# A change to a kernel

A Trainium2 kernel in raw Bass. Each change is traced through the code before it is run; then its result is given, and at the end why.

## The inputs

The reference program's inputs, by name, type and shape:

~~~text
x: float32 [16, 256, 128]
ctx_512: float32 [16, 64, 64]
L0_attn_qkv_w: float32 [128, 384]
L0_attn_qkv_b: float32 [384]
L0_attn_out_w: float32 [128, 128]
L0_attn_out_b: float32 [128]
L0_xattn_Wk: float32 [128, 128]
L0_xattn_bk: float32 [128]
L0_xattn_Wq: float32 [128, 128]
L0_xattn_bq: float32 [128]
L0_xattn_Wv: float32 [128, 128]
L0_xattn_bv: float32 [128]
L0_xattn_Wck: float32 [64, 128]
L0_xattn_bck: float32 [128]
L0_xattn_Wcq: float32 [128, 128]
L0_xattn_bcq: float32 [128]
L0_xattn_Wcv: float32 [64, 128]
L0_xattn_bcv: float32 [128]
L0_xattn_Wp: float32 [128, 128]
L0_xattn_bp: float32 [128]
L0_ffn_gate_w: float32 [128, 4]
L0_ffn_gate_b: float32 [4]
L0_ffn_dp_w1: float32 [128, 64]
L0_ffn_dp_b1: float32 [64]
L0_ffn_dp_w2: float32 [64, 1]
L0_ffn_dp_b2: float32 [1]
L0_ffn_ew1: float32 [4, 128, 256]
L0_ffn_eb1: float32 [4, 256]
L0_ffn_ew2: float32 [4, 256, 128]
L0_ffn_eb2: float32 [4, 128]
L1_attn_Wqkv: float32 [384, 128]
L1_attn_bqkv: float32 [384]
L1_attn_Wgate: float32 [128, 128]
L1_attn_bgate: float32 [128]
L1_attn_Wout: float32 [128, 128]
L1_attn_bout: float32 [128]
L1_attn_pos_bias: float32 [68, 16]
L1_attn_offsets: int32 [68]
L1_xattn_Wq: float32 [128, 128]
L1_xattn_Wkv: float32 [256, 64]
L1_xattn_Wo: float32 [128, 128]
L1_ffn_Wg: float32 [128, 8]
L1_ffn_gamma: float32 [8, 128]
L1_ffn_beta: float32 [8, 128]
L1_ffn_W1: float32 [8, 128, 512]
L1_ffn_b1: float32 [8, 512]
L1_ffn_W2: float32 [8, 512, 128]
L1_ffn_b2: float32 [8, 128]
L2_attn_Wqkv_w: float32 [384, 128]
L2_attn_Wqkv_b: float32 [384]
L2_attn_out_w: float32 [128, 128]
L2_attn_out_b: float32 [128]
L2_xattn_Wq: float32 [128, 128]
L2_xattn_bq: float32 [128]
L2_xattn_Wk: float32 [64, 128]
L2_xattn_bk: float32 [128]
L2_xattn_Wv: float32 [64, 128]
L2_xattn_bv: float32 [128]
L2_xattn_Wo: float32 [128, 128]
L2_xattn_bo: float32 [128]
L2_ffn_g1: float32 [128]
L2_ffn_w_qkv: float32 [128, 384]
L2_ffn_w_o: float32 [128, 128]
L2_ffn_g2: float32 [128]
L2_ffn_w_router: float32 [128, 8]
L2_ffn_w1: float32 [8, 128, 256]
L2_ffn_w2: float32 [8, 256, 128]
L3_attn_w_qkv: float32 [384, 128]
L3_attn_w_proj: float32 [128, 128]
L3_attn_b_proj: float32 [128]
L3_xattn_Wq: float32 [128, 1024]
L3_xattn_Wk: float32 [64, 1024]
L3_xattn_Wv: float32 [64, 1024]
L3_xattn_Wo: float32 [1024, 128]
L3_xattn_bo: float32 [128]
L3_ffn_keys: float32 [16, 128]
L3_ffn_w1: float32 [16, 512, 128]
L3_ffn_b1: float32 [16, 512]
L3_ffn_w2: float32 [16, 128, 512]
L3_ffn_b2: float32 [16, 128]
L3_ffn_rw: float32 [16, 128]
L3_ffn_rb: float32 [16]
~~~

## The kernel

This version passes the check below. Parts that the changes do not touch are left out, as marked.

~~~python
import concourse.bass as bass
from concourse import mybir
from contextlib import ExitStack
import numpy as np
F32 = mybir.dt.float32
BF16 = mybir.dt.bfloat16
I32 = mybir.dt.int32
ALU = mybir.AluOpType
ACT = mybir.ActivationFunctionType
AX = mybir.AxisListType
NCH = 8
STOP = 13
# ... lines 13 to 17 left out
class Count:
    def __init__(self, sem):
        self.sem, self.total = sem, 0
class Ev:
    def __init__(self, count, n, unit=1):
        self.sem, self.base, self.n, self.unit = count.sem, count.total, n, unit
        count.total += n * unit
    def at(self, i):
        assert 0 <= i < self.n, (i, self.n)
        return self.sem, self.base + (i + 1) * self.unit
    def inc(self):
        return self.sem, 1
# ... lines 30 to 32 left out
    def at(self, i):
        return self.slots[i % len(self.slots)].at(i // len(self.slots))
    def inc(self, i):
        return self.slots[i % len(self.slots)].sem, 16
# ... lines 37 to 39 left out
    def inc(self):
        self.n += 1
        return self.sem, 1
    def now(self):
        return self.sem, self.n
class Chip:
    def __init__(self, nc, A, ctx):
# ... lines 47 to 51 left out
        self.PS = ctx.enter_context(nc.psum_tensor("ps", [128, 8, 512], F32))
        self.WB = sb("WB", [128, 4352])
        self.idf = sb("idf", [128, 128])
# ... lines 55 to 73 left out
        self.PT = sb("PT", [128, 4, 1024])
# ... lines 75 to 93 left out
    def sb(self, name, shape, dt=F32):
        return self.ctx.enter_context(self.nc.sbuf_tensor(name, shape, dt))
    def sem(self, name):
        return self.ctx.enter_context(self.nc.semaphore(name))
    def count(self, name):
# ... lines 99 to 101 left out
    def ev(self, name, n, unit=1):
        return Ev(self.count(name), n, unit)
    def landings(self, name, ring, n, per):
        return DmaEv([self.count(f"{name}{i}") for i in range(ring)], n, per)
    def xt(self, c):
        return self.XT[:, 512 * c:512 * c + 512]
    def xc(self, c):
# ... lines 109 to 116 left out
class Weights:
    def __init__(self, K, half, names, whole=False):
        self.K, self.names, self.ap = K, names, {}
# ... lines 120 to 122 left out
        for key, name in names:
            ap = K.A[name]
            if key in ("vb", "ob", "cvb") or name == "L1a_bg":
# ... lines 126 to 134 left out
        self.at = self.landed.at(0)
# ... lines 136 to 140 left out
def head_weights(K, half, pre, extra=()):
# ... lines 142 to 144 left out
class Begin:
    def __init__(self, K):
        self.K = K
# ... lines 148 to 150 left out
    def sp(self, e):
        K, A = self.K, self.K.A
        s = self.const.sem
        e.dma_start(K.idf[:, :], A["c_ident"]).then_inc(s, 16)
# ... lines 155 to 170 left out
    def dve(self, e):
        K = self.K
# ... lines 173 to 178 left out
        e.tensor_copy(K.idb[:, :], K.idf[:, :]).then_inc(*self.set.inc())
    def done(self, e):
        for ev in (self.const, self.inputs, self.set):
            e.wait_ge(*ev.at(0))
class Tail:
    def __init__(self, K, kind, W, g=None, turned=True, bank=7, out=None):
        self.K, self.kind, self.W, self.g, self.turn, self.bank = K, kind, W, g, turned, bank
# ... lines 186 to 195 left out
        self.turned = K.ev("x_turned", 8 * turned)
        self.xt = K.ev("xt_ready", 8 * turned)
    def done(self, e):
        e.wait_ge(*self.x.at(7))
        if self.turn:
            e.wait_ge(*self.xt.at(7))
    def pool_bias(self, e, c):
        x = self.K.xc(c)
# ... lines 204 to 211 left out
        self.K.pj = self.rr.at(c)
    def dve_residual(self, e, c):
        K = self.K
# ... lines 215 to 222 left out
        e.tensor_tensor(rr[:, :, :], K.PS[:, self.bank, :].rearrange("p (a b) -> p a b", a=4), K.xc(c), ALU.add
# ... lines 224 to 227 left out
    def rows(self, c):
        K = self.K
        return K.xc(c) if self.kind == "own" else K.RR[c % 2 if self.kind == "ln" else 0]
# ... lines 231 to 233 left out
        K, n, rr = self.K, self.norm(c), self.rows(c)
# ... lines 235 to 243 left out
        K = self.K
# ... lines 245 to 249 left out
        K, n = self.K, self.norm(c, second)
# ... lines 251 to 256 left out
        K, n = self.K, self.norm(c)
# ... lines 258 to 263 left out
    def pool_square(self, e, c):
        K = self.K
        rr = K.RR[0][:, :, :]
        if c > 0:
            e.wait_ge(*self.turned.at(c - 1))
        if self.kind == "keep":
            e.wait_ge(*self.rr.at(c))
            e.tensor_tensor(K.xc(c), K.xc(c), rr, ALU.add).then_inc(*self.x.inc())
            src = rr
        else:
            e.wait_ge(*self.x.at(c))
            src = K.xc(c)
        e.tensor_tensor(K.RR[1][:, :, :], src, src, ALU.mult).then_inc(*self.square.inc())
    def dve_mean_square(self, e, c):
        K, n = self.K, self.norm(c, True)
# ... lines 279 to 285 left out
        K, n = self.K, self.norm(c, True)
# ... lines 287 to 291 left out
    def pe_turn(self, e, c):
        K = self.K
        pj = K.pj_take(e)
        e.wait_ge(*(self.x if self.kind in ("ln", "own") else self.scaled).at(c))
        for i in range(4):
            src = K.X[:, 4 * c + i, :] if self.kind in ("ln", "own") else K.RR[1][:, i, :]
            k = e.transpose(pj[:, 128 * i:128 * i + 128], src, K.idf[:, :])
        k.then_inc(*self.turned.inc())
        K.pj = self.xt.at(c)
    def act_turn(self, e, c):
        K = self.K
        e.wait_ge(*self.turned.at(c))
# ... lines 304 to 342 left out
class Heads:
# ... lines 344 to 353 left out
    def at(self, g, off):
        return self.unit_at.get(g - off)
# ... lines 356 to 358 left out
    def advance(self):
        if not self.stopped:
            self.stopped = next(self.steps, None) == "big" and self.late
# ... lines 362 to 408 left out
    def split_events(self, n, per):
        K = self.K
# ... lines 411 to 414 left out
        self.stacked = K.landings("stacked", 3, n, 12)
    def act_hi(self, e, n, src, ready, parts=128):
        K = self.K
# ... lines 418 to 424 left out
        K = self.K
# ... lines 426 to 448 left out
        K = self.K
# ... lines 450 to 465 left out
        K = self.K
# ... lines 467 to 471 left out
        K.pj = self.mt.at(n)
    def act_mt(self, e, n):
        K = self.K
# ... lines 475 to 485 left out
        K = self.K
# ... lines 487 to 490 left out
    def pe_tvt(self, e, f, last):
        K = self.K
        pj = K.pj_take(e)
        e.wait_ge(*self.tv.at(f))
        for qt in range(2):
            for g in range(2):
                k = e.transpose(pj[:, 256 * qt + 128 * g:256 * qt + 128 * g + 128],
                                K.TV[:, 256 * g + 128 * qt:256 * g + 128 * qt + 128], K.idf[:, :])
        k.then_inc(*self.tvt.inc())
        K.pj = last
    def dve_normalise(self, e, f, oo, half):
        K = self.K
# ... lines 503 to 515 left out
        K = self.K
# ... lines 517 to 527 left out
    def pe_oot(self, e, i, oo, ready, done):
        K = self.K
        pj = K.pj_take(e)
        e.wait_ge(*ready)
        for qt in range(2):
            k = e.transpose(pj[:, 128 * qt:128 * qt + 128], oo[:, qt, :], K.idf[:, :])
        k.then_inc(*self.oot.inc())
        K.pj = done
    def act_ot(self, e, u):
        K = self.K
# ... lines 538 to 544 left out
        K = self.K
# ... lines 546 to 558 left out
        K = self.K
# ... lines 560 to 565 left out
        K = self.K
# ... lines 567 to 577 left out
    def act_exp(self, e, x, n, free, ready):
        K = self.K
        e.wait_ge(*ready)
        if free is not None:
            e.wait_ge(*free)
        st = K.PS[:, 2 + 2 * (x % 2):4 + 2 * (x % 2), 0:n]
        e.activation(K.PT[:, x % 4, 0:2 * n].rearrange("p (a k) -> p a k", a=2), st, ACT.Exp, bias=0.0, scale=RS8
                     ).then_inc(*self.exp.inc())
    def pe_cross_pv(self, e, x, f, b, half):
        K = self.K
        if half == 0 and f > 0:
            e.wait_ge(*self.tv.at(f - 1))
        e.wait_ge(*self.exp.at(x))
        for i in range(4):
            k = e.matmul(K.PS[32 * i:32 * i + 18, 6, 256 * half:256 * half + 256], K.VB[:, b, 4 * half + i, :],
                         K.PT[:, x % 4, 256 * i:256 * i + 256], start=True, stop=True)
        k.then_inc(*self.pv.inc())
class CrossSetup:
    def __init__(self, K, st, W, second):
        self.K, self.st, self.W = K, st, W
        self.second = second
        self.kone = K.ev("kc_ones", 1, 16)
        self.vzero = K.ev("vb_zero", 1)
        self.vone = K.ev("vb_ones", 1)
        self.kp = K.ev("kc_proj", 2)
        self.kf = K.ev("kc_flat", 2)
# ... lines 604 to 611 stand in the diff
        e.wait_ge(*self.kone.at(0))
        e.wait_ge(*self.vone.at(0))
        e.wait_ge(*(self.va if self.W["cvb"] is None else self.vd).at(3))
    def pe(self, e):
        K, W = self.K, self.W
        for n in range(2):
            pj = K.pj_take(e)
            e.matmul(pj.rearrange("p (a b) -> p a b", a=8), W["ck"],
                     K.CT[:, 512 * n:512 * n + 512].rearrange("p (a b) -> p a b", a=8),
                     start=True, stop=True).then_inc(*self.kp.inc())
            K.pj = self.kf.at(n)
            yield
        yield
        yield "big"
        for r in range(4):
            pj = K.pj_take(e)
            for i in range(4):
                b = 4 * r + i
                for h in range(2):
                    k = e.matmul(pj[64 * h:64 * h + 64, 128 * i + 64 * h:128 * i + 64 * h + 64], K.CT[:, 64 * b:64 * b + 64],
                                 W["cv"][:, 64 * h:64 * h + 64], start=True, stop=True)
            k.then_inc(*self.vp.inc())
            K.pj = (self.va if W["cvb"] is None else self.vd).at(r)
            yield
    def act_flat(self, e, n):
        K, W = self.K, self.W
# ... lines 638 to 643 left out
    def act(self, e):
        K, W, st = self.K, self.W, self.st
# ... lines 646 to 654 left out
        yield "big"
        if W["cvb"] is None:
            e.wait_ge(*self.vzero.at(0))
        for r in range(4):
            if W["cvb"] is None:
# ... lines 660 to 662 left out
                e.activation(K.VB[64:128, 4 * r:4 * r + 4, :, 9:17], v[64:128, :, 8:16, :], ACT.Copy, bias=0.0, scale=1.0
                             ).then_inc(*self.va.inc())
# ... lines 665 to 673 left out
    def dve(self, e):
        K, W, st = self.K, self.W, self.st
        yield "big"
# ... lines 677 to 683 left out
        for r in range(4):
            if W["cvb"] is not None:
                b3 = W["cvb"].rearrange("p (q k) -> p q k", k=8)
# ... lines 687 to 691 left out
                k.then_inc(*self.vd.inc())
# ... lines 693 to 709 left out
    def sp(self, e):
        K = self.K
# ... lines 712 to 719 left out
        yield "big"
# ... lines 721 to 723 left out
class SelfAttention(Heads):
    LE, MBT, CMBT, TV, GATE = 12, 9, 11, (5, 9, 11), 8
    def __init__(self, K, prev, W, mode, rope=False, reps=1, gate=False, cross=False, kind="ln", g=None, lead=0, ring=0, again=False):
        self.K, self.prev, self.W, self.mode, self.rope = K, prev, W, mode, rope
# ... lines 728 to 740 left out
        self.OUT, self.TURN = self.OOS + 1, 6 if cross or gate else 5
        self.Q, self.KP, self.V = (-30, -20, -13) if cross else (-29, -20, -19) if rope else (-29, -27, -19) if gate else (-29, -24, -19)
        self.QSTK, self.KSTK = (-26, -17) if cross else (-26, -21) if reps > 1 else (-20, -14)
        self.stack_slots = 3 if reps > 1 else 6
        self.plan(units, start, L, start[-1] + self.OUT + 12)
        self.base = {b // 2: start[u] for u, (b, r) in enumerate(units) if r == 0 and b % 2 == 0}
        self.first_at = {s: c for c, s in self.base.items()}
        self.last = {b // 2: u for u, (b, r) in enumerate(units) if r == reps - 1 and b % 2 == 1}
        self.out_at = {start[u] + self.OUT: c for c, u in self.last.items()}
        self.setup = CrossSetup(K, self, W, 20) if cross else None
        self.plan_splits()
        nu = len(units)
        self.nx, self.np = 8 + 2 * cross, 4 + 2 * cross
        self.nf, self.nm = 2 + cross, 1 + cross
        self.rope_tables = (W["rc"], W["rs"]) if rope else None
        self.mask = W["mask"].bitcast(BF16) if mode == "add" else None
        self.mrow = 50 if mode == "add" else 48
        self.rows_in = K.ev("mask_rows_in", 1, 16 * 24) if mode == "add" else None
        self.ones_in = K.ev("ks_ones_in", 1, 16 * 6) if again else None
        nff = len(self.ff_splits) - 2 * cross
        self.proj = K.ev("proj", 2 * nff if rope else nff)
        self.took = K.ev("proj_took", 2 * nff if rope else 0)
# ... lines 763 to 769 stand in the diff
        self.negmax = K.ev("negmax", nu * self.nm)
        self.mbt = K.ev("mb_turned", nu * self.nm)
        self.mt = K.ev("mt", nu * self.nm)
        self.shift = K.landings("shift", 2, nu, 2)
        self.xshift = K.landings("xshift", 2, nu * cross, 1)
        self.st = K.ev("scores", nu * self.nx)
        self.exp = K.ev("exp", nu * self.nx)
        self.biased = K.ev("scores_biased", nu * self.nx if mode == "bias" else 0)
        self.pv = K.ev("pv", nu * self.np)
        self.tv = K.ev("tv", nu * self.nf)
        self.tvt = K.ev("tv_turned", nu * self.nf)
        self.nrm = K.ev("normalised", nu * self.nf)
        self.gmm, self.gadd = K.ev("gate_mm", 16 * gate), K.ev("gate_add", 16 * gate)
        self.gexp, self.gate_ok = K.ev("gate_exp", 16 * gate), K.ev("gate_ready", 16 * gate)
        self.oo = K.ev("oo_ready", nu if gate or cross else 0)
        self.oot = K.ev("oo_turned", nu)
        self.ot = K.ev("ot", nu)
        self.tail = Tail(K, kind, W, g)
        self.tail.turn_off = 9 if kind == "keep" else self.TURN
        self.bias = BiasSetup(K, self, W) if mode == "bias" else None
    def plan_splits(self):
        rows = []
        if self.cross:
# ... lines 793 to 808 left out
    def done(self, e):
        self.tail.done(e)
# ... lines 811 to 831 left out
        K, W, m = self.K, self.W, self.ff_of[n]
# ... lines 833 to 840 left out
        K.pj = self.took.at(i) if self.rope else self.ff_at(m)
    def act_proj(self, e, n, kind, key):
        K, W, m = self.K, self.W, self.ff_of[n]
# ... lines 844 to 854 left out
        K, W, m = self.K, self.W, self.ff_of[n]
# ... lines 856 to 866 left out
        K, m = self.K, self.ff_of[n]
# ... lines 868 to 883 left out
        K = self.K
# ... lines 885 to 903 left out
        K, s = self.K, self.rows_in.sem
# ... lines 905 to 916 left out
        K = self.K
# ... lines 918 to 922 left out
        K = self.K
# ... lines 924 to 930 left out
        K = self.K
# ... lines 932 to 937 left out
    def pe_values(self, e, c):
        K = self.K
# ... lines 940 to 944 left out
        K.pj = (self.vact if self.W["vb"] is None else self.vdve).at(c)
# ... lines 946 to 950 left out
    def act_values(self, e, c):
        K = self.K
        e.wait_ge(*self.vproj.at(c))
        self.values_free(e, c)
        e.activation(K.VA[self.set(c)][:, :, 0:8], K.PS[:, 7, :].rearrange("p (a k) -> p a k", k=8), ACT.Copy, bias=0.0,
                     scale=1.0).then_inc(*self.vact.inc())
    def dve_values(self, e, c):
        K = self.K
# ... lines 959 to 964 left out
        k.then_inc(*self.vdve.inc())
# ... lines 966 to 970 left out
        K, mode = self.K, self.mode
# ... lines 972 to 991 left out
        K, mode = self.K, self.mode
# ... lines 993 to 1008 left out
        K = self.K
# ... lines 1010 to 1027 left out
        K, mode = self.K, self.mode
# ... lines 1029 to 1046 left out
    def pe_exp_mask(self, e, u, s):
        K, mode = self.K, self.mode
# ... lines 1049 to 1052 left out
        for i in range(2):
            hh = 8 * i + s
            s_ = st[:, i, :]
            if mode == "bias":
                k = e.matmul(s_[:, 256:384], K.idf[:, :], self.bias.KB[:, hh, 0:128], start=False, stop=True)
# ... lines 1058 to 1066 left out
        K = self.K
# ... lines 1068 to 1076 left out
    def pe_pv(self, e, u, j):
        K = self.K
# ... lines 1079 to 1083 left out
        if j == 0 and bb == 0 and self.units[u][1] == 0:
            e.wait_ge(*(self.vact if self.W["vb"] is None else self.vdve).at(c))
        e.wait_ge(*self.exp.at(x + 1))
        g = j % 2
        for kt in range(2):
            for i in range(4):
                lo = 128 if kt == 1 and self.causal else 0
                o = 256 if kt == 1 else 0
                pt = K.PT[:, (x + i // 2) % 4, 0:2 * self.width].rearrange("p (a k) -> p a k", a=2)
# ... lines 1093 to 1097 left out
        K = self.K
# ... lines 1099 to 1103 left out
        K.pj = self.gadd.at(u)
    def dve_gate_bias(self, e, u):
        K = self.K
# ... lines 1107 to 1117 left out
        K = self.K
# ... lines 1119 to 1124 left out
        K = self.K
# ... lines 1126 to 1133 left out
        K = self.K
# ... lines 1135 to 1194 left out
        K, LE = self.K, self.LE
# ... lines 1196 to 1259 left out
        K, LE = self.K, self.LE
# ... lines 1261 to 1301 left out
        K, LE = self.K, self.LE
# ... lines 1303 to 1345 left out
        K, LE = self.K, self.LE
# ... lines 1347 to 1366 left out
        K, LE = self.K, self.LE
# ... lines 1368 to 1387 left out
class BiasSetup:
    def __init__(self, K, st, W):
        self.K, self.W = K, W
# ... lines 1391 to 1393 left out
        sc, sd, se = (K.PT[:, i, :] for i in range(3))
# ... lines 1395 to 1418 left out
        self.turned = K.ev("bias_mirror", 16)
    def sp(self, e):
        K = self.K
# ... lines 1422 to 1431 left out
        K, W, dv = self.K, self.W, self.K.dv
# ... lines 1433 to 1474 left out
    def act(self, e):
        K = self.K
# ... lines 1477 to 1480 left out
        for i in range(16):
            dst = (self.KB if i < 8 else self.QB)[:, 2 * (i % 8):2 * (i % 8) + 2, :]
            e.wait_ge(*self.anti.at(i))
            e.activation(dst, K.PS[:, 7, :].rearrange("p (h k) -> p h k", h=2), ACT.Copy, bias=0.0, scale=1.0
                         ).then_inc(*self.turned.inc())
    def pe(self, e):
        K, W = self.K, self.W
# ... lines 1488 to 1505 left out
        K.pj = self.took.at(2)
        for i in range(16):
# ... lines 1508 to 1512 left out
            K.pj = self.turned.at(i)
        e.wait_ge(*self.turned.at(15))
class CrossAttention(Heads):
    LE = 5
    def __init__(self, K, prev, W, kind="ln", g=None, lead=0, late=False):
        self.K, self.prev, self.W = K, prev, W
# ... lines 1519 to 1533 left out
        self.shift = K.landings("shift", 2, 16, 1)
# ... lines 1535 to 1539 left out
    def done(self, e):
        self.tail.done(e)
# ... lines 1542 to 1548 left out
        K = self.K
# ... lines 1550 to 1553 left out
        K.pj = self.ff.at(c)
    def act_q(self, e, c):
        K = self.K
# ... lines 1557 to 1610 left out
        K, LE = self.K, self.LE
# ... lines 1612 to 1646 left out
        K, LE = self.K, self.LE
# ... lines 1648 to 1674 left out
        K, LE = self.K, self.LE
# ... lines 1676 to 1694 left out
        K = self.K
# ... lines 1696 to 1717 left out
class Gates:
    def __init__(self, K, prev, W, E, kind, top=0):
        self.K, self.prev, self.W, self.E, self.kind = K, prev, W, E, kind
# ... lines 1721 to 1730 left out
        self.hmm, self.hrelu = K.ev("expert_up", 8 * L0), K.ev("expert_h_act", 8 * L0)
        self.zmm = K.ev("expert_down", L0)
# ... lines 1733 to 1742 left out
        self.rows = K.ev("token_rows", 1 if top else 0)
        self.dispatch = Dispatch(K, self, W, E, top) if top else None
        self.MK = K.OT[2][:, 0:32 * E].rearrange("p (t e) -> p t e", e=E) if top else self.RK
    def pe(self, e):
        K, W, E = self.K, self.W, self.E
# ... lines 1748 to 1777 left out
        for c in range(9):
            if c < 8:
                if c >= 2:
                    e.wait_ge(*self.gt_copy.at(c - 2))
                for i in range(4):
                    k = e.transpose(K.PS[0:E, 4 + c % 2, 128 * i:128 * i + 128], self.GW[:, 4 * c + i, :], K.idf[:, :])
# ... lines 1784 to 1792 left out
    def hid(self, c):
        return self.K.PT[0:64, c // 2, 512 * (c % 2):512 * (c % 2) + 512]
    def act(self, e):
        K, W, E = self.K, self.W, self.E
# ... lines 1797 to 1824 left out
    def table(self, r, half):
        K, E = self.K, self.E
        return K.PT[:, 2 * half + r % 2, 0:self.T * E * E].rearrange("p (t x y) -> p t x y", t=self.T, x=E)
    def dve_compare(self, e, r, v):
        E, T = self.E, self.T
# ... lines 1830 to 1846 left out
    def pool(self, e):
        E, T = self.E, self.T
# ... lines 1849 to 1857 left out
    def dve(self, e):
        K, W, E, dv = self.K, self.W, self.E, self.K.dv
# ... lines 1860 to 1911 left out
        for c in range(8):
            e.wait_ge(*self.b2.at(c))
            e.tensor_tensor(K.xc(c), K.xc(c), K.PS[:, 2 + c % 2, :].rearrange("p (a b) -> p a b", a=4), ALU.add
                            ).then_inc(*self.x.inc())
    def dve_entropy(self, e):
        K, dv, z, a, o = self.K, self.K.dv, self.Z, self.ZA, self.ZE
# ... lines 1918 to 1936 left out
    def done(self, e):
        e.wait_ge(*(self.g if self.kind == "L2" else self.x).at(0 if self.kind == "L2" else 7))
class RouterWeights:
    def __init__(self, K, W):
        self.K, self.W = K, W
# ... lines 1942 to 1946 left out
        K, W = self.K, self.W
# ... lines 1948 to 1951 left out
    def pe(self, e):
        e.wait_ge(*self.made.at(0))
        e.matmul(self.K.PS[:, 1, 0:16], self.W["one"], self.sq, start=True, stop=True).then_inc(*self.norms.inc())
        e.wait_ge(*self.row.at(0))
class Dispatch:
    def __init__(self, K, gates, W, E, top):
        self.K, self.gates, self.W, self.E, self.top = K, gates, W, E, top
        self.NB = 16 * top + E - 1
        self.pitch = 1028
        small = K.RR[0][:, :, :].rearrange("p a b -> p (a b)")
        self.IDX = small[:, 0:32 * top].bitcast(I32)
        self.GK = small[:, 128:128 + 32 * top]
        self.EB = small[0:1, 256:256 + 2 * self.NB].bitcast(I32)
        self.PK = K.RR[1][:, :, :].rearrange("p a b -> p (a b)")[:, 0:32 * top].rearrange("p (t k) -> p t k", k=top)
# ... lines 1966 to 1973 left out
    def pe(self, e):
        K, W, n = self.K, self.W, 32 * self.E
# ... lines 1976 to 1979 left out
        e.matmul(pj[:, 0:n], W["one"], mk, start=True, stop=True).then_inc(*self.counted.inc())
        K.pj = self.read.at(0)
    def dve(self, e):
        K, E, dv, top, NB = self.K, self.E, self.K.dv, self.top, self.NB
# ... lines 1984 to 2023 left out
            k = e.tensor_tensor(part, part, self.first[:, h:h + 1, :].to_broadcast([128, 16, E]), ALU.add)
        k.then_inc(*dv.inc())
        e.wait_ge(*dv.now())
        self.pick(e, by_expert(pos), self.PK)
        e.tensor_copy(self.IDX, self.PK.rearrange("p t k -> p (t k)")).then_inc(*self.idx.inc())
        self.pick(e, self.gates.GW, self.GK.rearrange("p (t k) -> p t k", k=top))
        iota = self.W["it"][0:1, 0:NB].rearrange("p (j o) -> p j o", o=1).to_broadcast([1, NB, E])
        for h in range(2):
            e.tensor_tensor(self.hot, cum[0:1, h:h + 1, :].to_broadcast([1, NB, E]), iota, ALU.is_le).then_inc(*dv.inc())
            e.wait_ge(*dv.now())
            e.tensor_reduce(self.ebf[:, NB * h:NB * h + NB], self.hot, axis=AX.X, op=ALU.add).then_inc(*dv.inc())
            e.wait_ge(*dv.now())
        e.tensor_scalar(self.EB, self.ebf, float(E - 1), float(self.pitch), ALU.min, ALU.mult).then_inc(*self.blocks.inc())
    def pick(self, e, values, out):
        dv = self.K.dv
        for k in range(self.top):
            t = self.tmp[3 + k % 2].rearrange("p (t e) -> p t e", e=self.E)
            e.scalar_tensor_tensor(out=t, in0=self.gates.RK, scalar=float(k), in1=values, op0=ALU.is_equal, op1=ALU.mult
                                   ).then_inc(*dv.inc())
            e.wait_ge(*dv.now())
            e.tensor_reduce(out[:, :, k], t, axis=AX.X, op=ALU.add).then_inc(*dv.inc())
        e.wait_ge(*dv.now())
class Capacity:
# ... lines 2047 to 2055 stand in the diff
        self.prev.done(e)
    def pool(self, e):
        self.prev.done(e)
    def pe(self, e):
        K, W = self.K, self.W
        cn = K.RC[0][:, 24:32]
        self.prev.done(e)
        for n in range(31):
            e.wait_ge(*self.count.at(n))
            e.matmul(K.PS[:, n % 2, 0:8], W["one"], cn, start=True, stop=True).then_inc(*self.total.inc())
        e.wait_ge(*self.eq.at(0))
        eq = K.PT[:, 1, 0:256]
        e.matmul(K.PS[:, 2, 0:256], W["triu"], eq, start=True, stop=True)
        e.matmul(K.PS[:, 2, 256:512], W["one"], eq, start=True, stop=True).then_inc(*self.before.inc())
    def dve(self, e):
        K, dv, gv = self.K, self.K.dv, self.gv
        cur = K.RC[0]
        cu, cand, tmp, cn = (cur[:, 8 * i:8 * i + 8] for i in range(4))
        cmp_ = K.PT[:, 0, 0:256].rearrange("p (e t) -> p e t", e=8)
        eqs = K.PT[:, 1, :]
        eq, tot, run, zero = eqs[:, 0:256], eqs[:, 256:512], eqs[:, 512:768], eqs[:, 768:800]
        def b8(v):
            return v.rearrange("p (e o) -> p e o", o=1).to_broadcast([128, 8, 32])
# ... lines 2079 to 2081 left out
        for n, bit in enumerate(range(29, -1, -1)):
# ... lines 2083 to 2087 left out
            e.tensor_reduce(cn, cmp_, axis=AX.X, op=ALU.add).then_inc(*self.count.inc())
            e.wait_ge(*self.total.at(n))
# ... lines 2090 to 2096 left out
        e.tensor_reduce(cn, cmp_, axis=AX.X, op=ALU.add).then_inc(*self.count.inc())
        e.tensor_tensor(eq.rearrange("p (e t) -> p e t", e=8), gv, b8(cu), ALU.is_equal).then_inc(*self.eq.inc())
        e.wait_ge(*self.total.at(30))
        e.tensor_scalar(tmp, K.PS[:, 0, 0:8], -1.0, 160.0, ALU.mult, ALU.add)
        e.wait_ge(*self.before.at(0))
# ... lines 2102 to 2114 left out
        e.tensor_tensor(run, run, eq, ALU.mult).then_inc(*dv.inc())
# ... lines 2116 to 2118 left out
        e.tensor_tensor(gv, gv, cmp_, ALU.mult).then_inc(*self.capped.inc())
        e.wait_ge(*self.capped.at(0))
class XHat:
    def __init__(self, K, prev):
        self.K, self.prev = K, prev
        self.up, self.flat = K.ev("expert_up", 8), K.ev("expert_h_act", 8)
        self.seed, self.root = K.ev("root_seed", 8), K.ev("root", 8)
        self.rows, self.down, self.xt = K.ev("expert_h_dve", 8), K.ev("expert_down", 8), K.ev("xt_ready", 8)
    def done(self, e):
        self.prev.done(e)
        e.wait_ge(*self.xt.at(7))
    def pe(self, e):
        K = self.K
        self.prev.done(e)
        for s in range(11):
            if s < 8:
                if s >= 2:
                    e.wait_ge(*self.flat.at(s - 2))
                for i in range(4):
                    k = e.transpose(K.PS[:, s % 2, 128 * i:128 * i + 128], K.XT[:, 512 * s + 128 * i:512 * s + 128 * i + 128],
                                    K.idf[:, :])
                k.then_inc(*self.up.inc())
            c = s - 3
            if c >= 0:
# ... lines 2143 to 2145 left out
                for i in range(4):
                    k = e.transpose(K.PS[:, 2 + c % 2, 128 * i:128 * i + 128], self.buf(c)[:, i, :], K.idf[:, :])
                k.then_inc(*self.down.inc())
    def buf(self, c):
        return self.K.PT[:, c // 2, 512 * (c % 2):512 * (c % 2) + 512].rearrange("p (a b) -> p a b", a=4)
    def act(self, e):
        K = self.K
# ... lines 2153 to 2163 left out
        K = self.K
# ... lines 2165 to 2187 left out
        K = self.K
# ... lines 2189 to 2194 left out
class Experts:
    def __init__(self, K, prev, W, E, F, names, func, GW, normed=False, last=False):
        self.K, self.prev, self.W, self.E, self.F, self.func = K, prev, W, E, F, func
# ... lines 2198 to 2200 left out
        self.N = 8 * E
# ... lines 2202 to 2204 left out
        self.we = K.landings("expert_in", 3, E, 3 if names[2] else 2)
        self.nx = K.ev("expert_x", self.N if normed else 0)
        self.up = K.ev("expert_up", self.N * self.nh)
        self.ha = K.ev("expert_h_act", self.N * self.na)
        self.hd = K.ev("expert_h_dve", self.N * (self.nh - self.na))
        self.dn = K.ev("expert_down", self.N)
        self.acc = K.ev("expert_acc", self.N)
        self.tail = Tail(K, "own", W, turned=not last)
    def done(self, e):
        self.tail.done(e)
    def load(self, e, x):
        K, F, nh = self.K, self.F, self.nh
# ... lines 2217 to 2231 left out
    def pe(self, e):
        K, nh = self.K, self.nh
        self.prev.done(e)
        for n in range(self.N + 2):
            if n < self.N:
# ... lines 2237 to 2265 left out
    def act(self, e):
        K, nh = self.K, self.nh
        self.prev.done(e)
        for n in range(self.N):
# ... lines 2270 to 2288 left out
    def dve(self, e):
        K, nh, E = self.K, self.nh, self.E
        self.prev.done(e)
        for n in range(self.N + 4):
            if n < self.N:
# ... lines 2294 to 2313 left out
            if 0 <= m < self.N:
# ... lines 2315 to 2321 left out
                                               op0=ALU.mult, op1=ALU.add)
                k.then_inc(*self.acc.inc())
                if x == E - 1:
                    e.wait_ge(*self.acc.at(m))
                    self.tail.dve_moments(e, c)
    def pool(self, e):
        K, W = self.K, self.W
        self.prev.done(e)
        if self.normed:
            for n in range(self.N):
                if n >= 2:
                    e.wait_ge(*self.up.at((n - 2) * self.nh + self.nh - 1))
                x = n // 8
                e.tensor_scalar(K.FF[n % 2][:, :], K.xt(n % 8), W["ga"][:, x:x + 1], W["be"][:, x:x + 1], ALU.mult, ALU.add
                                ).then_inc(*self.nx.inc())
        for c in range(8):
            self.tail.pool_root(e, c)
class ChosenExperts:
    def __init__(self, K, prev, W, D, names, func, last=False):
        self.K, self.prev, self.W, self.D, self.names, self.func, self.last = K, prev, W, D, names, func, last
        self.E, self.top, self.NB, self.TC = D.E, D.top, D.NB, D.pitch
        self.N = 2 * self.NB
        self.table = K.SKB[:, 0:self.E * self.TC]
# ... lines 2345 to 2351 stand in the diff
        self.XS = [K.nc.dram_tensor(f"sorted_rows{h}", (128 * self.NB, 128), F32).ap() for h in range(2)]
        self.YS = [K.nc.dram_tensor(f"sorted_results{h}", (128 * self.NB, 128), F32).ap() for h in range(2)]
        self.zero = K.ev("gap_zero", 1)
# ... lines 2355 to 2361 stand in the diff
        self.yb = K.ev("expert_acc", self.N)
        self.stored = K.landings("block_out", 4, self.N, 1)
        self.gathered = K.landings("gathered", 4, 16 * self.top, 2)
        self.summed = K.ev("gather_sum", 8 * self.top)
        self.tail = Tail(K, "own", W, turned=not last)
    def done(self, e):
        self.tail.done(e)
    def block(self, halves, n):
        j = n % self.NB
        return halves[n // self.NB][128 * j:128 * j + 128, :]
    def pool_zero(self, e):
        e.memset(self.K.TV[:, 0:128], 0.0).then_inc(*self.zero.inc())
    def sp_zero(self, e):
        z = self.K.TV[:, 0:128].rearrange("p (o k) -> p o k", o=1).to_broadcast([128, self.NB, 128])
        e.wait_ge(*self.zero.at(0))
        for h in range(2):
            e.dma_start(self.XS[h].rearrange("(a p) k -> p a k", p=128), z
                        ).then_inc(self.zeroed.sem, 16)
    def sp(self, e):
        K, N = self.K, self.N
        w1, w2, b1 = self.names
        for x in range(self.E):
            t = self.table[:, self.TC * x:self.TC * x + self.TC]
# ... lines 2385 to 2410 stand in the diff
            if c % 4 == 0:
                for m in range(self.NB * (c // 4 + 1) - 4, self.NB * (c // 4 + 1)):
                    e.wait_ge(*self.stored.at(m))
            for j in range(4 * top):
                i, t, k = 4 * top * c + j, 4 * c + j % 4, j // 4
                if i >= 8:
                    e.wait_ge(*self.summed.at((i - 8) // 4))
                q = top * t + k
                e.indirect_dma_start(self.YG[i % 8], None, self.YS[c // 4], bass.IndirectOffsetOnAxis(ap=D.IDX[:, q:q + 1], axis=0)
                                     ).then_inc(*self.gathered.inc(i // 2))
            if c > 0:
                self.tail.pool_root(e, c - 1)
        self.tail.pool_root(e, 7)
    def pe(self, e):
        K, N = self.K, self.N
        self.prev.done(e)
        e.wait_ge(*self.loaded.at(0))
        for n in range(N + 3):
            if n < N:
# ... lines 2430 to 2436 stand in the diff
                e.wait_ge(*self.wt.at(m))
                if m >= 2:
                    e.wait_ge(*self.hidden.at(m - 2))
                for hc in range(4):
                    k = e.matmul(K.PS[:, 2 + m % 2, 128 * hc:128 * hc + 128], self.WT[m % 3][:, 128 * hc:128 * hc + 128],
                                 self.XC[m % 3], start=True, stop=True)
                k.then_inc(*self.up.inc())
            m = n - 3
            if m >= 0:
                e.wait_ge(*self.hidden.at(m))
                if m >= 2:
                    e.wait_ge(*self.yb.at(m - 2))
                for hc in range(4):
                    k = e.matmul(K.PS[:, 4 + m % 2, 0:128], self.HB[m % 3][:, hc, :],
                                 self.WT[m % 3][:, 512 + 128 * hc:640 + 128 * hc], start=hc == 0, stop=hc == 3)
                k.then_inc(*self.dn.inc())
        if not self.last:
            for c in range(8):
                self.tail.pe_turn(e, c)
    def act(self, e):
        K, N = self.K, self.N
        self.prev.done(e)
        for n in range(N + 1):
            if n < N:
# ... lines 2461 to 2477 left out
    def dve_sum(self, e, s):
        K, D, top = self.K, self.D, self.top
        c, k = s // top, s % top
        if k > 0:
            e.wait_ge(*self.summed.at(s - 1))
        for j in range(4):
            i, t = 4 * s + j, 4 * c + j
            e.wait_ge(*self.gathered.at(i // 2))
            q = top * t + k
# ... lines 2487 to 2489 left out
        if k == top - 1:
# ... lines 2491 to 2493 left out
                self.tail.dve_norm(e, c - 1)
    def dve(self, e):
        K, N, NB, TC = self.K, self.N, self.NB, self.TC
        self.prev.done(e)
        e.wait_ge(*self.D.blocks.at(0))
        e.wait_ge(*self.loaded.at(0))
        sums, s = 8 * self.top, 0
        for n in range(N):
            at = e.value_load(self.D.EB[0:1, n:n + 1], min_val=0, max_val=(self.E - 1) * TC)
            if n >= 3:
                e.wait_ge(*self.dn.at(n - 3))
            e.tensor_copy(self.WT[n % 3], self.table[:, bass.ds(at, TC)]).then_inc(*self.wt.inc())
            e.wait_ge(*self.turned.at(n))
            e.tensor_copy(self.XC[n % 3], K.PS[:, n % 2, 0:128]).then_inc(*self.xc.inc())
            if n >= NB + 12 and s < sums // 2 and (n - NB - 12) * (sums // 2) >= s * (NB - 14):
                self.dve_sum(e, s)
                s += 1
        while s < sums:
            self.dve_sum(e, s)
            s += 1
        self.tail.dve_norm(e, 7)
class LinearAttention:
# ... lines 2516 to 2522 stand in the diff
        self.tail = Tail(K, "ln", W)
    def done(self, e):
        self.tail.done(e)
    def parts(self, b):
        kv = self.K.PT[:, b % 4, :]
        return (kv[:, 0:256].rearrange("p (i k) -> p i k", i=2), kv[:, 256:514].rearrange("p (i k) -> p i k", i=2),
                kv[:, 600:744], kv[:, 760:792].rearrange("p (i k) -> p i k", i=2))
    def pe(self, e):
        K, W = self.K, self.W
        self.prev.done(e)
        e.wait_ge(*W.at)
        for s in range(50):
            if s % 4 == 0 and s < 32:
                c = s // 4
                pj = K.pj_take(e)
                e.matmul(pj, W["q"], K.xt(c), start=True, stop=True).then_inc(*self.qmm.inc())
                K.pj = self.q.at(c)
            if s % 2 == 1 and s < 32:
                b = s // 2
                pj = K.pj_take(e)
                for i in range(2):
                    k = e.matmul(pj[:, 256 * i:256 * i + 256], K.XT[:, 256 * b + 128 * i:256 * b + 128 * i + 128], W["kv"],
                                 start=True, stop=True)
                k.then_inc(*self.kvmm.inc())
                K.pj = self.v.at(b)
            if s % 2 == 0 and 0 <= s - 2 < 32:
# ... lines 2549 to 2552 left out
                e.wait_ge(*self.one.at(b))
# ... lines 2554 to 2570 left out
            if s % 2 == 0 and 0 <= s - 6 < 32:
# ... lines 2572 to 2574 left out
                for qt in range(2):
                    k = e.transpose(pj[:, 128 * qt:128 * qt + 128], K.OO[b % 2][:, qt, :], K.idf[:, :])
# ... lines 2577 to 2583 left out
    def act(self, e):
        K = self.K
        self.prev.done(e)
        for s in range(50):
# ... lines 2588 to 2593 left out
            if s % 2 == 1 and s < 32:
# ... lines 2595 to 2597 left out
                e.wait_ge(*self.kvmm.at(b))
# ... lines 2599 to 2613 left out
        K = self.K
# ... lines 2615 to 2646 left out
    def pool(self, e):
        self.prev.done(e)
        e.wait_ge(*self.W.at)
        for s in range(50):
            if s % 2 == 1 and s < 32:
# ... lines 2652 to 2655 left out
                e.memset(vr[:, :, 128:129], 1.0).then_inc(*self.one.inc())
# ... lines 2657 to 2664 left out
        self.ev = ev
    def at(self, c):
        return self.ev.at(4 * c + 3)
class WideCross:
    def __init__(self, K, prev):
        self.K, self.prev = K, prev
# ... lines 2671 to 2673 left out
        self.W = {"ob": S[:, 3072:3200]}
# ... lines 2675 to 2691 left out
    def done(self, e):
        self.tail.done(e)
    def sp_early(self, e):
        K, s = self.K, self.win.sem
# ... lines 2696 to 2706 left out
    def pe_setup(self, e):
        K = self.K
        e.wait_ge(*self.win.at(0))
        for n in range(2):
            for i in range(4):
                k = e.transpose(K.PS[:, n, 128 * i:128 * i + 128], self.wq[:, 512 * n + 128 * i:512 * n + 128 * i + 128],
                                K.idf[:, :])
            k.then_inc(*self.wt.inc())
        for n, w in ((2, self.wk), (3, self.wv)):
            for i in range(8):
                k = e.transpose(K.PS[:, n, 64 * i:64 * i + 64], w[:, 128 * i:128 * i + 128], K.idf[0:64, 0:64])
# ... lines 2718 to 2741 left out
        K = self.K
# ... lines 2743 to 2755 left out
        K = self.K
# ... lines 2757 to 2761 left out
        K.pj = self.g.at(4 * c + j)
    def act_g(self, e, c, j):
        K = self.K
# ... lines 2765 to 2771 left out
        K = self.K
# ... lines 2773 to 2775 left out
        K.pj = self.u.at(4 * c + j)
    def act_u(self, e, c, j):
        K = self.K
# ... lines 2779 to 2786 left out
        K = self.K
# ... lines 2788 to 2796 left out
    def dve_shift(self, e, t):
        K = self.K
# ... lines 2799 to 2805 left out
        e.tensor_tensor(K.PT[:, t % 4, :].rearrange("p (h m) -> p h m", h=16), s,
                        K.M3[t % 2][:, :, 0:1].to_broadcast([128, 16, 64]), ALU.subtract).then_inc(*self.sub.inc())
    def act_exp(self, e, t):
        p = self.K.PT[:, t % 4, :]
        e.wait_ge(*self.sub.at(t))
        e.activation(p, p, ACT.Exp, bias=0.0, scale=0.125).then_inc(*self.exp.inc())
    def dve_normalise(self, e, t):
        K = self.K
        p = K.PT[:, t % 4, :].rearrange("p (h m) -> p h m", h=16)
# ... lines 2815 to 2821 left out
    def pe_turn(self, e, t):
        K = self.K
# ... lines 2824 to 2826 left out
        for i in range(8):
            k = e.transpose(K.PS[:, 4 + i // 4, 128 * (i % 4):128 * (i % 4) + 128], K.PT[:, t % 4, 128 * i:128 * i + 128],
                            K.idf[:, :])
        k.then_inc(*self.t.inc())
    def act_turn(self, e, t):
        K = self.K
# ... lines 2833 to 2838 left out
        K = self.K
# ... lines 2840 to 2901 left out
def program(nc, A, out, stop=STOP):
    ctx = ExitStack()
    with ctx:
        K = Chip(nc, A, ctx)
        W = [head_weights(K, 0, "L0a", [("rc", "rope0_c"), ("rs", "rope0_s")]),
             head_weights(K, 1, "L0x", [("cq", "L0x_wcq"), ("ck", "L0x_wck"), ("cv", "L0x_wcv"),
                                        ("cqb", "L0x_bcq"), ("ckb", "L0x_bck"), ("cvb", "L0x_bcv")]),
# ... lines 2909 to 2915 left out
             head_weights(K, 1, "L2x", [("ck", "L2x_wck"), ("cv", "L2x_wcv"), ("ckb", "L2x_bck"), ("cvb", "L2x_bcv")]),
             head_weights(K, 0, "L2f", [("rc", "rope2_c"), ("rs", "rope2_s")]),
             Weights(K, 1, [("gw", "L2f_gw"), ("tri", "c_tri"), ("triu", "c_triu"), ("one", "c_ones128")]),
             Weights(K, 0, [("q", "L3a_wq"), ("kv", "L3a_wkv"), ("o", "L3a_wo"), ("ob", "L3a_bo")]),
             None,
             Weights(K, 0, [("key", "L3f_key"), ("rw", "L3f_rw"), ("rb", "L3f_rb"), ("tri", "c_tri"), ("b2", "L3f_b2"),
                            ("one", "c_ones128"), ("buf", "c_buf"), ("buf2", "c_buf"), ("triu", "c_triu"),
# ... lines 2923 to 2942 left out
        g12 = Gates(K, s11, W[12], 16, "L3", top=4)
# ... lines 2944 to 2948 left out
        block = ctx.enter_context(nc.Block())
        @block.tensor
# ... lines 2951 to 2954 left out
        @block.scalar
# ... lines 2956 to 2959 left out
        @block.vector
# ... lines 2961 to 2965 left out
        @block.gpsimd
# ... lines 2967 to 2974 left out
        @block.sync
        def _(e):
# ... lines 2977 to 2979 left out
            before = begin
            for n, group in enumerate(groups):
                before.done(e)
# ... lines 2983 to 2995 left out
                before = group[-1]
            y = out.rearrange("b (t p) d -> p (b t) d", p=128)
            for c in range(8):
                e.wait_ge(*before.tail.x.at(c))
                e.dma_start(y[:, 4 * c:4 * c + 4, :], K.xc(c)).then_inc(stored.sem, 16)
# ... lines 3001 to 3004 left out
def _consts():
# ... lines 3006 to 3026 left out
    big = np.float32(-10000.0 * 8 ** 0.5)
    hi = (np.array([big]).view(np.uint32) & np.uint32(0xFFFF0000)).view(np.float32)[0]
    lo = np.float32(big - hi)
    dq = np.where(k[None, :] > k[:, None], 1.0, 0.0)
    dk = dq.T
    one, zer = np.ones((128, 128)), np.zeros((128, 128))
    c["c_addm"] = _bf(np.concatenate([hi * dq, hi * one, hi * dk, lo * dk, hi * one, hi * dk, lo * one, lo * dk], 1))
# ... lines 3034 to 3120 left out
~~~

## The check

Each version is built for the chip and then run in the instruction-level simulator with its race detector on. The run must end, and the outputs must be finite and agree with the reference within bounds. A version can fail by a data race, a semaphore race, a deadlock, NaN or inf, wrong values, a read of memory that it has not written, or a refusal by the build. The simulator fills memory that was never written with NaN and refuses most reads of bytes that still belong to an earlier tile. The race detector takes semaphore waits and drains, with what follows from them, as order. Queue order serves between TensorE's matmuls and transposes, except in the row-tile case below; on another engine it does not order a compute instruction's write after an earlier compute instruction's read, whatever the distance. It also counts as data races, when nothing orders them, two engines on one PSUM bank and 32-partition quadrant, reads included; two matmuls from different row tiles of one tiling mode into one bank and quadrant; and two Pool instructions in which different Q7 cores both read or both write the same 16 partitions, the cores being counted from each operand's start partition. A wait on an engine's compute instruction covers its earlier compute instructions. Most reads of SBUF or PSUM bytes last written under another tensor's name are refused, padding included.

## Change 1, to the kernel above

~~~diff
--- before.py
+++ after.py
@@ -604,8 +604,8 @@
         self.k1 = K.ev("kc_even", 2)
         self.k2 = K.ev("kc_odd", 2)
         self.vp = K.ev("vb_proj", 4)
-        self.va = K.ev("vb_act", 4 if W["cvb"] is None else 0)
-        self.vd = K.ev("vb_dve", 0 if W["cvb"] is None else 4)
+        self.va = K.ev("vb_set", 4 if W["cvb"] is None else 0)
+        self.vd = K.ev("vb_set", 0 if W["cvb"] is None else 4)
     def ready(self, e):
         e.wait_ge(*self.k1.at(1))
         e.wait_ge(*self.k2.at(1))
@@ -763,7 +763,7 @@
         self.ff = K.ev("ff_ready", nff)
         self.vproj = K.ev("v_proj", 8)
         no_vb = W["vb"] is None
-        self.vact, self.vdve = K.ev("v_act", 8 * no_vb), K.ev("v_dve", 8 - 8 * no_vb)
+        self.vact, self.vdve = K.ev("v_set", 8 * no_vb), K.ev("v_set", 8 - 8 * no_vb)
         self.split_events(len(self.splits), 12)
         self.mx = K.ev("mx", nu * (16 + 4 * cross))
         self.mxfree = K.ev("mx_free", nu * (16 + 4 * cross))
@@ -2047,9 +2047,9 @@
     def __init__(self, K, prev, W, GW):
         self.K, self.prev, self.W = K, prev, W
         self.gv = GW.rearrange("p t e -> p e t")
-        self.count, self.total = K.ev("cap_count", 32), K.ev("cap_total", 32)
-        self.eq, self.before = K.ev("cap_eq", 1), K.ev("cap_before", 1)
-        self.capped = K.ev("capped", 1)
+        self.count, self.total = K.ev("expert_x", 32), K.ev("expert_up", 32)
+        self.eq, self.before = K.ev("expert_h_dve", 1), K.ev("expert_down", 1)
+        self.capped = K.ev("expert_acc", 1)
     def done(self, e):
         e.wait_ge(*self.capped.at(0))
     def act(self, e):
@@ -2345,7 +2345,7 @@
         big = K.BIG
         self.WT = [big[:, 2112 + 1030 * i:2112 + 1030 * i + self.TC] for i in range(3)]
         self.HB = [big[:, 5202 + 512 * i:5714 + 512 * i].rearrange("p (a b) -> p a b", a=4) for i in range(3)]
-        self.XB = [big[:, 6738 + 128 * i:6866 + 128 * i] for i in range(4)]
+        self.XB = [K.PT[:, 0, 128 * i:128 * i + 128] for i in range(8)]
         self.YB = [big[:, 7250 + 128 * i:7378 + 128 * i] for i in range(4)]
         self.XC = [big[:, 7762 + 128 * i:7890 + 128 * i] for i in range(3)]
         self.YG = [big[:, 8146 + 128 * i:8274 + 128 * i] for i in range(8)]
@@ -2355,7 +2355,7 @@
         self.zeroed = K.ev("gaps_zeroed", 1, 16 * 2)
         self.loaded = K.ev("expert_in0", 1, 16 * 3 * self.E)
         self.scattered = [K.ev(f"scattered{h}", 1, 16 * 16 * self.top) for h in range(2)]
-        self.xb = K.landings("block_in", 4, self.N, 1)
+        self.xb = K.landings("block_in", 8, self.N, 1)
         self.turned, self.xc = K.ev("block_turned", self.N), K.ev("expert_x", self.N)
         self.wt = K.ev("block_weights", self.N)
         self.up, self.hidden, self.dn = K.ev("expert_up", self.N), K.ev("expert_h_act", self.N), K.ev("expert_down", self.N)
@@ -2385,26 +2385,27 @@
             e.dma_start(t[:, 0:512], K.A[w1][x]).then_inc(self.loaded.sem, 16)
             e.dma_start(t[:, 512:1024], K.A[w2][x]).then_inc(self.loaded.sem, 16)
             e.dma_start(t[:, 1024:1028], K.A[b1][x]).then_inc(self.loaded.sem, 16)
-        for n in range(N + 4):
+        for n in range(N + 7):
             if n < N:
                 if n % self.NB == 0:
                     e.wait_ge(*self.scattered[n // self.NB].at(0))
-                if n >= 4:
-                    e.wait_ge(*self.turned.at(n - 4))
-                e.dma_start(self.XB[n % 4], self.block(self.XS, n)).then_inc(*self.xb.inc(n))
-            m = n - 4
+                if n >= 8:
+                    e.wait_ge(*self.turned.at(n - 8))
+                e.dma_start(self.XB[n % 8], self.block(self.XS, n)).then_inc(*self.xb.inc(n))
+            m = n - 7
             if m >= 0:
                 e.wait_ge(*self.yb.at(m))
                 e.dma_start(self.block(self.YS, m), self.YB[m % 4]).then_inc(*self.stored.inc(m))
     def pool(self, e):
         K, D, top = self.K, self.D, self.top
-        self.prev.done(e)
         e.wait_ge(*self.zeroed.at(0))
         e.wait_ge(*D.idx.at(0))
         e.wait_ge(*D.gates.rows.at(0))
         for t in range(32):
             for k in range(top):
                 i = top * t + k
+                if t >= 16:
+                    e.wait_ge(*self.xc.at(i - 16 * top))
                 e.indirect_dma_start(self.XS[t // 16], bass.IndirectOffsetOnAxis(ap=D.IDX[:, i:i + 1], axis=0),
                                      K.XT[:, 128 * t:128 * t + 128], None).then_inc(self.scattered[t // 16].sem, 16)
         for c in range(8):
@@ -2430,7 +2431,7 @@
                 e.wait_ge(*self.xb.at(n))
                 if n >= 2:
                     e.wait_ge(*self.xc.at(n - 2))
-                e.transpose(K.PS[:, n % 2, 0:128], self.XB[n % 4], K.idf[:, :]).then_inc(*self.turned.inc())
+                e.transpose(K.PS[:, n % 2, 0:128], self.XB[n % 8], K.idf[:, :]).then_inc(*self.turned.inc())
             m = n - 2
             if 0 <= m < N:
                 e.wait_ge(*self.xc.at(m))
@@ -2516,7 +2517,7 @@
     def __init__(self, K, prev, W):
         self.K, self.prev, self.W = K, prev, W
         self.qmm, self.q = K.ev("proj", 8), K.ev("ff_ready", 8)
-        self.kvmm, self.k, self.v, self.one = K.ev("v_proj", 16), K.ev("lin_k", 16), K.ev("v_act", 16), K.ev("lin_one", 16)
+        self.kvmm, self.k, self.v, self.one = K.ev("v_proj", 16), K.ev("lin_k", 16), K.ev("v_set", 16), K.ev("lin_one", 16)
         self.cmm, self.bd = K.ev("lin_ctx_mm", 16), K.ev("lin_ctx", 16)
         self.omm, self.oo = K.ev("pv", 16), K.ev("normalised", 16)
         self.oot, self.ot = K.ev("oo_turned", 16), K.ev("ot", 16)
~~~

### Trace

1. The hunks in order.
 - CrossSetup: `va` and `vd` both take the name `vb_set`; the unused one has size 0.
 - SelfAttention: `vact` and `vdve` both take `v_set`, again with one of size 0.
 - Capacity: `count` moves to `expert_x`, `total` to `expert_up`, `eq` to `expert_h_dve`, `before` to `expert_down`, `capped` to `expert_acc`. Sizes stay 32, 32, 1, 1, 1.
 - ChosenExperts: `XB` moves from 4 slots of `K.BIG` to 8 slots of 128 columns in `K.PT[:, 0, :]`.
 - ChosenExperts: `block_in` becomes a ring of 8 semaphores.
 - ChosenExperts.sp: load reuse distance 8, store lag 7, loop to `N + 7`.
 - ChosenExperts.pool: `self.prev.done(e)` goes; scatters with `t >= 16` wait on `xc.at(i - 16 * top)`.
 - ChosenExperts.pe: the transpose reads `XB[n % 8]`.
 - LinearAttention: `v` moves from `v_act` to `v_set`.

2. How a shared name counts. `Ev.__init__` stores `count.total` as `base`, then does `count.total += n * unit`. `at(i)` returns `base + (i + 1) * unit`. So the next user of a name starts from the declared sizes of earlier users, not from the increments they make. Names already shared in the passing code (`expert_up` in Gates, XHat, Experts and ChosenExperts) show that `K.count(name)` hands back one counter per name; its body is left out. A name is safe to share only where declared size equals increments issued, if a later user of that name is waited on.

3. `vb_set`. PE's `pe` loop makes 4 `vp` steps, `for r in range(4)`. On the activation side `.then_inc(*self.va.inc())` sits in that loop once, or `k.then_inc(*self.vd.inc())` on the DVE side once. Declared 4 and 0, issued 4. The sizes agree.

4. `v_set`. Each chunk has one `vact` or one `vdve` increment: `act_values(c)` and `dve_values(c)` each end in one, for 8 chunks. Declared 8 plus 0, so the sum fits. LinearAttention declares 16 and `K.pj = self.v.at(b)` runs for b = 0..15. The question is whether one stage's ACT increments may interleave with another's DVE increments. The stage list and unit plans are left out, so this remains an unproven possibility.

5. Capacity, counted by hand. `pe` is printed in full: `for n in range(31):` waits `self.count.at(n)` and ends its matmul with `.then_inc(*self.total.inc())`. That gives n = 0..30, hence 31 increments of `total`. No other line of `pe` increments it; the last two matmuls increment only `before`. The declaration is `K.ev("expert_up", 32)`. Declared 32, issued 31.

6. Is there a 32nd increment elsewhere? `total` is the count of matmuls that sum `cn`. On DVE the loop `for n, bit in enumerate(range(29, -1, -1))` has 30 trips, each waiting `self.total.at(n)` for n = 0..29, then `e.wait_ge(*self.total.at(30))`. The highest index waited is 30, value `base + 31`. DVE lines are partly left out, but an increment of `total` from DVE would break these waits' meaning, since they stand for PE results. `act` is not printed whole, yet has no part in the sum. So 31 it is. In the kernel before the change `cap_total` was private and the 32nd unit was simply never waited on.

7. `count` likewise: 30 trips with `.then_inc(*self.count.inc())` plus one after the loop, 31 in the printed lines, against `K.ev("expert_x", 32)`. PE waits `count.at(30)` at most. `eq`, `before` and `capped` are 1 and 1 each, so those three agree.

8. What the missing unit does to later users. Capacity works on an 8-expert gate, and the `L2f` weights with `triu` come before the L3 weights in the list. The later L3 stage `g12 = Gates(..., 16, "L3", top=4)` has a Dispatch, whose shape fits ChosenExperts, with `self.up = K.ev("expert_up", self.N)` and `self.xc = K.ev("expert_x", self.N)`. With base B, real value on entry is B - 1. `up.at(i)` asks B + i + 1, which is met only by increment i + 2. The last, `up.at(N - 1)`, asks B + N while the semaphore ends at B + N - 1.

9. Tracing ChosenExperts, top = 4, E = 16: NB = 64 + 15 = 79, N = 158. DVE issues xc 0 as B to the semaphore; PE at n = 2, m = 0 waits `xc.at(0)`, needing B + 1, which is xc 1. DVE's xc 1 needs `turned.at(1)`, which PE issued at n = 1, so the start survives one late. At the end PE, n = 159, m = 157, waits `xc.at(157)` = B + 158, and DVE has only 158 increments, leaving B + 157. PE stops for ever; `dn` and `yb` for the last blocks follow.

10. An Experts stage after Capacity meets it sooner. Its `up` is `expert_up`; `pool` waits `self.up.at(...)` when normed, and its other engines consume `up` up to the last index in left-out lines. XHat also takes 8 of `expert_up`. Whichever is next, waits come late by one, which over-waits and creates no new data race from this cause, then the final one is unmet.

11. XB ring. Load n waits `turned.at(n - 8)` and writes slot n % 8; the only printed reader is transpose n - 8. That closes reuse. The size is 8 x 128 = 1024, exactly PT's row. First write follows `scattered[0]`, which follows `D.idx`; whether Dispatch scratch in left-out lines lies in PT is not visible.

12. Store lag and half boundary, leaving the missing unit aside. SP at n = 79 waits `scattered[1]`; that needs `xc.at(63)`, in half 0, whose loads precede. SP at n = 78 stores m = 71, needing loads up to 74. Gathers need `stored` 75..78, issued at n = 82..85, while DVE starts sums at n = 91. No cycle arises here. The final trip n = 164 stores m = 157.

13. Pool without `prev.done`. Scatter reads XT and IDX after `idx` and `zeroed`; gathers wait on `stored`, which lies behind the whole block chain. No fault follows from printed lines.

14. Weighing. The certain fault is the declared 32 against 31 increments on now-shared names: it holds on every schedule and ends in an unmet wait. The cross-engine `v_set` sharing and the PT overlap are only possible, resting on left-out lines. The expected first failure is a hang.

Verdict before the run: it deadlocks (chance of passing: 4 in 100).

### Result

The version deadlocked.

~~~text
DeadlockException: Deadlock detected!
simulate(): machine quiescent with 23 timeline(s) still parked — deadlock:
  core 0 I-28748: parked on SemWait { wait: SyncWait { sync_type: semaphore, id: 148, ant_name: Some("x_ready"), wait_mode: sem_ge_imm, wait_value: Some(76), wait_reg: None }, receive_overhead_ns: 29 }
  core 0 I-39411: parked on SemWait { wait: SyncWait { sync_type: semaphore, id: 151, ant_name: Some("x_turned"), wait_mode: sem_ge_imm, wait_value: Some(76), wait_reg: None }, receive_overhead_ns: 8 }
[cut]
~~~

## Trying a fix

Steps 5 to 8 and 10: Capacity reserves 32 for 31 increments. The waits for 76 on `x_ready` and `x_turned`, likely chunk 3 of the next expert tail, sit downstream; the rest is cut. A repair must declare 31 for `total` and also `count`, keeping the shared names.

~~~diff
--- before.py
+++ after.py
@@ -2048,5 +2048,5 @@
         self.K, self.prev, self.W = K, prev, W
         self.gv = GW.rearrange("p t e -> p e t")
-        self.count, self.total = K.ev("expert_x", 32), K.ev("expert_up", 32)
+        self.count, self.total = K.ev("expert_x", 31), K.ev("expert_up", 31)
         self.eq, self.before = K.ev("expert_h_dve", 1), K.ev("expert_down", 1)
         self.capped = K.ev("expert_acc", 1)
~~~

With 31 declared and 31 issued, the next users of `expert_x` and `expert_up` start from the real values, and every `at` index, at most 30, stays in range. No space or order changes. The risk is a second fault behind the hang: the block ring in `K.PT[:, 0, :]` against Dispatch work still running after `idx`, or interleaved increments on `v_set`. Both rest on left-out lines, so passing is likelier than not. Chance of passing: 71 in 100.

The patched version passed the check.

The run confirms the cause: two counts changed and the version passed, though it was not run on a chip. The patch cures the fault, adds no wait and gives up nothing; the shared names stay. Placing the stuck wait in the next expert tail was a guess at left-out lines, which the pass does not test. The forecast's doubts over `v_set` and `K.PT` did not come true, but no run tested those hunks alone.

## Why change 1 failed

The deciding rule comes from the code: `Ev.__init__` advances the shared counter by the declared size, `count.total += n * unit`, so a declaration on a shared name must equal the increments issued wherever a later event takes the same name and is waited on. Before the change, `cap_count` and `cap_total` appear to be private names, so the unused unit harmed nothing. A chip would hang too (not run): the Trainium skill's page on debugging hangs lists unsatisfiable semaphore waits as a usual cause.

The trace in hindsight. The forecast was right, and its cause is the real one. Steps 5 to 7 decided it. Step 6 has a false remark: "`act` is not printed whole". It is printed whole: `def act(self, e):` followed by `self.prev.done(e)`, which supports the count. Step 9's arithmetic follows from its premises, but the message does not fit `ChosenExperts` as the stuck stage: there `pe_turn` comes after the whole block loop, while a wait for the fourth turn implies three turns already made. Step 10, the `Experts` case, is likely what was met, though it rested on left-out lines. The patched version eases the doubts of steps 4 and 11, and agrees with step 13, for the simulator: `v_set`, the `PT` slots and the dropped `prev.done` passed there together.

To carry over. When events move onto a shared counter whose base advances by declared size, count the increments each event really issues; a spare unit that was harmless on a private semaphore makes a later user's waits ask for one increment too many, and a wait on its last event is never met.
